# A change to a kernel

A Trainium2 kernel in raw Bass. Each change is traced through the code before it is run; then its result is given, and at the end why.

## The inputs

From the reference program:

~~~python
kernel_name = 'mk_gnn_resnorm_d1_gnn_r8_7450f4'
_drawn_inputs = setup_inputs
def setup_inputs(seed: int=0):
    np.random.seed(seed)
    _w = jnp.asarray
    def _rec_inputs():
        import jax
        import jax.numpy as jnp
        _gk = jax.random.key(seed)
        x = -0.0002117 + 1 * jax.random.normal(jax.random.fold_in(_gk, 1), (12500, 256), jnp.float32)
        src = jax.random.randint(jax.random.fold_in(_gk, 2), (200000,), 0, 12500, jnp.int32)
        dst = jnp.minimum((12500 * jax.random.uniform(jax.random.fold_in(_gk, 3), (200000,)) ** 2.0).astype(jnp.int32), 99999)
        _o = jnp.argsort(dst, stable=True)
        src = src[_o]
        dst = dst[_o]
        return (x, src, dst)
    x, src, dst = _rec_inputs()
    def _L0_gnn_setup():
        import jax, jax.numpy as jnp
        import numpy as np
        N_NODES = 12500
        N_EDGES = 200000
        D_FEAT = 256
        HIDDEN = 256
        OUT = 256
        def _glorot(key, shape):
            fan_in, fan_out = shape
            lim = np.sqrt(6.0 / (fan_in + fan_out))
            return jax.random.uniform(key, shape, jnp.float32, -lim, lim)
        def _sage_conv(x, src, dst, W_l, b_l, W_r):
            msgs = x[src]
            agg = jax.ops.segment_sum(msgs, dst, num_segments=N_NODES)
            deg = jax.ops.segment_sum(jnp.ones((src.shape[0],), x.dtype), dst, num_segments=N_NODES)
            mean = agg / jnp.maximum(deg, 1.0)[:, None]
            return mean @ W_l + b_l + x @ W_r
        key = jax.random.key(seed)
        ks = jax.random.split(key, 8)
        x = jax.random.normal(ks[0], (N_NODES, D_FEAT), jnp.float32)
        edge_index = jax.random.randint(ks[1], (2, N_EDGES), 0, N_NODES, jnp.int64)
        return {'x': x, 'edge_index': edge_index, 'W1_l': _glorot(ks[2], (D_FEAT, HIDDEN)), 'b1': jnp.zeros((HIDDEN,), jnp.float32), 'W1_r': _glorot(ks[3], (D_FEAT, HIDDEN)), 'W2_l': _glorot(ks[4], (HIDDEN, HIDDEN)), 'b2': jnp.zeros((HIDDEN,), jnp.float32), 'W2_r': _glorot(ks[5], (HIDDEN, HIDDEN)), 'W3': _glorot(ks[6], (HIDDEN, OUT)), 'b3': jnp.zeros((OUT,), jnp.float32)}
    _L0_gnn_all = _L0_gnn_setup()
    _L0_gnn_in = {k: v for k, v in _L0_gnn_all.items() if k in ('W1_l', 'b1', 'W1_r', 'W2_l', 'b2', 'W2_r', 'W3', 'b3')}
    del _L0_gnn_all
    return {'x': x, 'src': src, 'dst': dst, 'L0_gnn_W1_l': _L0_gnn_in['W1_l'], 'L0_gnn_b1': _L0_gnn_in['b1'], 'L0_gnn_W1_r': _L0_gnn_in['W1_r'], 'L0_gnn_W2_l': _L0_gnn_in['W2_l'], 'L0_gnn_b2': _L0_gnn_in['b2'], 'L0_gnn_W2_r': _L0_gnn_in['W2_r'], 'L0_gnn_W3': _L0_gnn_in['W3'], 'L0_gnn_b3': _L0_gnn_in['b3']}
def setup_inputs(seed=0):
    import zlib
    import numpy as np
    out = dict(_drawn_inputs(seed))
    spreads = {'L0_gnn_b1': (0.0, 0.1), 'L0_gnn_b2': (0.0, 0.1), 'L0_gnn_b3': (0.0, 0.1)}
    factors = {}
    for name, (base, spread) in spreads.items():
        noise = np.random.default_rng([zlib.crc32(name.encode()), seed]).standard_normal(out[name].shape)
        drawn = base * np.exp(spread * noise) if base else spread * noise
        out[name] = jnp.asarray(drawn.astype(out[name].dtype))
    for name, factor in factors.items():
        out[name] = (out[name] * factor).astype(out[name].dtype)
    return out
~~~

## The kernel

This version passes the check below. Parts that the changes do not touch are left out, as marked.

~~~python
from contextlib import ExitStack
import concourse.bass as bass
from concourse import mybir
N, E, D = 12500, 200000, 256
P = 128
WN = 125
NW = N // WN
GB = 4
R = 4
NB = (E + P - 1) // P
NT = (NB + P - 1) // P
NG = (NB + GB - 1) // GB
GT = P // GB
GP = NT * GT
FULL = E // P
TAIL = E - FULL * P
BIG = 20000.0
RW = D + 1
EPS = 1e-5
HW = 5
HB = 340
HT = (HB + P - 1) // P
HK = HT * P
T0 = HB // P
C0 = T0 * P
NC = (NT - T0) * P
G0 = HB // GB
NGG = NG - G0
KJ = (N + P - 1) // P
CD = 5
CH = WN // CD
JP = 100
CJ = CD * JP
PART = 5
PARTS = CH // PART
PW = PART * CD
SJ = 5
STEPS = JP // SJ
FG = 13
FN = FG * CD * SJ
SLOTS = 2
SW = 2 * (P + CJ)
STORE = (7, 11, 17, 19)
BANKS = 3
STAGE = 48
TAIL_GROUPS = NGG - 4 - STAGE * (HW + 1) - STEPS + 8
assert STEPS == 4 * PARTS and CD * CH == WN and 2 * FG >= CH and TAIL_GROUPS == 2
MAGIC = 12582912.0
def group_at(i):
    return NG - 1 - i // 2 if i % 2 else G0 + i // 2
def hot_end(w):
    return 4 + STAGE * (w + 1) + STAGE
def window_order():
    u0 = HB / NB
    def end(w):
        if w < HW:
            return hot_end(w) / NGG
        a, b = (max(0.0, ((w + k) / NW) ** 0.5 - u0) / (1 - u0) for k in range(2))
        return 2 * b if b <= 0.5 else 2 * (1 - a) if a >= 0.5 else 1.0
    return sorted(range(NW), key=lambda w: (end(w), w))
ORDER = window_order()
C_ID, C_RES, C_WT, C_BS, C_N = 0, P, P + WN, P + WN + NW, P + WN + NW + HW * CH
D_TRI, D_W, D_ONE, D_LAST, D_LIM, D_POS, D_RB, D_N = 0, NW, NW + 1, NW + 2, NW + 3, NW + 7, NW + 7 + NG, \
# ... lines 64 to 94 left out
ALU = mybir.AluOpType
ACT = mybir.ActivationFunctionType
F32 = mybir.dt.float32
BF16 = mybir.dt.bfloat16
I32 = mybir.dt.int32
I16 = mybir.dt.int16
AX = mybir.AxisListType
def build(nc, x, src, dst, W1l, b1, W1r, W2l, b2, W2r, W3, b3, c_f, c_s, c_win, c_node, out):
    z_dram = nc.dram_tensor("z_rows", (N, D), F32).ap()
    g_dram = nc.dram_tensor("bounds", (2, NT, GT), F32).ap()
    h_dram = nc.dram_tensor("h_cols", (NW, P, 2 * WN), F32).ap()
    a_dram = nc.dram_tensor("counts", (HW * PARTS, P, JP * PW), F32).ap()
    with ExitStack() as ctx:
        def sb(name, shape, dt=F32):
            return ctx.enter_context(nc.sbuf_tensor(name, shape, dt))
        def psum(name, shape):
            return ctx.enter_context(nc.psum_tensor(name, shape, F32))
        def sem(name):
            return ctx.enter_context(nc.semaphore(name))
        acc = sb("acc", [P, (NW + 1) * RW])
        ring = sb("ring", [P, R, GB, RW])
        scol = sb("scol", [P, NC], I32)
        dcol = sb("dcol", [P, NC], I16)
        oh = sb("oh", [P, 5, GB, WN])
        scratch = sb("scratch", [P, 2 * JP * PW + 2 * SJ * (WN + RW)])
        oh1 = sb("oh1", [P, SLOTS * SW], BF16)
        key = sb("key", [P, 2, HK])
        iota = sb("iota", [P, CJ + FN], I16)
        w1 = sb("w1", [P, 2, 2, D])
        w2 = sb("w2", [P, 2, 2 * D])
        w3 = sb("w3", [P, 2, D])
        b1c = sb("b1c", [P, 2])
        b2c = sb("b2c", [P, 2])
        one = sb("one", [1, P])
        zero = sb("zero", [P, 1])
        cf = sb("cf", [P, C_N])
        deg = sb("deg", [P, 1])
        rdeg = sb("rdeg", [P, NW])
        work = sb("work", [P, 8 * D])
        xt, mean, zb, sq, y = (work[:, a:a + n] for a, n in (
            (0, 2 * D), (2 * D, D), (3 * D, 2 * D), (6 * D, D), (7 * D, D)))
        tT = work[:, 5 * D:5 * D + 4 * WN].rearrange("p (a n) -> p a n", a=4)
        hT = sb("hT", [P, 4 * WN])
        NH = HW * CH
        tables = sb("tables", [65, NGG * 4], I32)
        tab = tables[0:1, :]
        tabh = tables[32:33, 0:2 * (NH + NW) + 1]
        win = tables[64:65, 0:NW + 1]
        eps = sb("eps", [P, 1])
        sm = sb("sm", [P, 2])
        var = sb("var", [P, 1])
        sd = sb("sd", [P, 1])
        rs = sb("rs", [P, 2])
        fbase = sb("fbase", [P, 2])
        ps4 = psum("ps4", [P, 4 * 512])
        psA, psD = ps4[:, 0:BANKS * 512], ps4[:, BANKS * 512:]
        psT = psum("psT", [P, 4 * 128])
        psY = psum("psY", [P, 2 * 512])
        psB = psum("psB", [P, 512])
        psH, psZ = psY[:, 0:512], psY[:, 512:]
# ... lines 155 to 179 left out
        u += 6
        m1 = scratch[0:NH, u:u + HB]
        u += HB
        k_lo, k_v, k_t, k_u = (scratch[:, u + k * HK:u + (k + 1) * HK] for k in range(4))
        u += 4 * HK
        k_i = k_u.bitcast(I32)
        assert u <= 2 * JP * PW + 2 * SJ * (WN + RW)
        u = o + 2832
        half = u + 2500
        src_parts = ((T0, T0 + 4), (NT - 1, NT), (T0 + 4, T0 + 8), (T0 + 8, NT - 1))
        dst_parts = ((T0, T0 + 4), (T0 + 4, T0 + 8), (T0 + 8, NT))
        ident, resid, wt, bs = (cf[:, a:a + n] for a, n in (
            (C_ID, P), (C_RES, WN), (C_WT, NW), (C_BS, NH)))
# ... lines 193 to 198 left out
                             "s_gd", "s_set", "s_zc"))
        s_ring1, s_za, s_nd = sem("s_ring1"), sem("s_za"), sem("s_nd")
        s_e0, s_e1, s_e2, s_e3, s_e4 = (sem(f"s_e{k}") for k in range(5))
        s_keys, s_keysT, s_limT, s_span, s_spanT = (
            sem(n) for n in ("s_keys", "s_keysT", "s_limT", "s_span", "s_spanT"))
        rows = [[sem(f"rows{l}_{k}") for k in range(R)] for l in range(2)]
        s_oh = [sem(f"s_oh{l}") for l in range(2)]
        s_mm = [sem(f"s_mm{l}") for l in range(2)]
        s_ad = [sem(f"s_ad{l}") for l in range(2)]
        s_gr = [sem(f"s_gr{l}") for l in range(2)]
        s_hot, s_cnt, s_bank, s_hadd, s_xused, s_fdone, s_fbase = (
            sem(n) for n in ("s_hot", "s_cnt", "s_bank", "s_hadd", "s_xused", "s_fdone", "s_fbase"))
        s_fall = [sem("s_fall0"), sem("s_fall1")]
        s_dbank = sem("s_dbank")
        s_tabh = sem("s_tabh")
        s_lin = [sem("s_lin0"), sem("s_lin1")]
        s_kept = sem("s_kept")
        s_x, s_dg, s_mean, s_T, s_tc, s_M1, s_h, s_M2, s_zb, s_z = (
            sem(n) for n in ("s_x", "s_dg", "s_mean", "s_T", "s_tc", "s_M1", "s_h", "s_M2", "s_zb", "s_z"))
        s_zd = [sem("s_zd0"), sem("s_zd1")]
        s_hd, s_hx = sem("s_hd"), sem("s_hx")
        s_x2, s_t2, s_T2, s_tc2, s_M3, s_y, s_act, s_sd, s_rs, s_o = (
            sem(n) for n in ("s_x2", "s_t2", "s_T2", "s_tc2", "s_M3", "s_y", "s_act", "s_sd", "s_rs", "s_o"))
        s_od = [sem("s_od0"), sem("s_od1")]
        credit = {s_mm[0]: 4, s_mm[1]: 4, s_ad[0]: 1, s_ad[1]: 1, s_T: 1, s_tc: 1, s_h: 1, s_z: 2,
                  s_T2: 1, s_tc2: 1, s_y: 3, s_sd: 1, s_cnt: 2, s_bank: 1, s_dbank: 1, s_kept: 32}
        def give(eng, *sems):
            for s in sems:
                eng.sem_inc(s, credit[s])
        block = ctx.enter_context(nc.Block())
        @block.sync
        def _(sp):
            def edges(a, v, t0, t1, s):
                sp.dma_start(ed_i[:, a, t0:t1, :],
                             v[t0 * P * P:t1 * P * P].rearrange("(t p e) -> p t e", p=P, e=P)).then_inc(s, 16)
            def tail(a, v, s):
                r = FULL - (NT - 1) * P
                sp.wait_ge(s_pad, a + 1)
                sp.dma_start(ed_i[0:r, a, NT - 1, :],
                             v[(NT - 1) * P * P:FULL * P].rearrange("(p e) -> p e", e=P)).then_inc(s, 16)
                sp.dma_start(ed_i[r:r + 1, a, NT - 1, 0:TAIL],
                             v[FULL * P:E].rearrange("(p e) -> p e", p=1)).then_inc(s, 16)
            edges(0, src, T0, T0 + 4, s_e0)
            sp.dma_start(cf[:], c_f).then_inc(s_k, 16)
            tail(0, src, s_e1)
            edges(0, src, T0 + 4, NT - 1, s_e2)
            edges(1, dst, 0, NT - 1, s_e3)
            tail(1, dst, s_e3)
            edges(0, src, 0, T0, s_e4)
            sp.dma_start(cs, c_s).then_inc(s_nd, 16)
            sp.dma_start(iota[:], c_node.to_broadcast([P, CJ + FN])).then_inc(s_w, 16)
            for j, w in enumerate((W1l, W1r)):
                sp.dma_start(w1[:, j], w.rearrange("(k p) n -> p k n", p=P)).then_inc(s_w, 16)
            for j, w in enumerate((W2l, W2r)):
                sp.dma_start(w2[:, :, j * D:(j + 1) * D], w.rearrange("(k p) n -> p k n", p=P)).then_inc(s_w, 16)
# ... lines 254 to 263 left out
            sp.wait_ge(s_gd, 32)
            sp.dma_start(lh, g_dram.rearrange("(o a) t g -> o a (t g)", o=1).to_broadcast([NW, 2, GP])).then_inc(s_gd, 16)
            def blocks(to, rows_dram, j0, n, s):
                sp.dma_start(to, rows_dram[j0 * P:(j0 + n) * P, :].rearrange("(j p) d -> p j d", p=P)).then_inc(s, 16)
            def last_block(to, rows_dram, j, s):
                n = min(P, N - j * P)
                sp.dma_start(to[0:n, :], rows_dram[j * P:j * P + n, :]).then_inc(s, 16)
            users = [0]
            last_use = [0, 0]
            def place(q):
                if last_use[q]:
                    sp.wait_ge(s_xused, last_use[q])
                users[0] += 1
                last_use[q] = users[0]
            def load_rows(rows_dram, t, s):
                n = min(SJ, KJ - t * SJ) - 1
                blocks(lin_x[:, t % 2, 0:n, 0:D], rows_dram, t * SJ, n, s)
                last_block(lin_x[:, t % 2, n, 0:D], rows_dram, t * SJ + n, s)
            def load_counts(w, t):
                q = t % 2
                sp.dma_start(lin_a[:, q].rearrange("p f n j -> p f (n j)"),
                             a_dram[w * PARTS:(w + 1) * PARTS, :, t * SJ * PW:(t + 1) * SJ * PW].rearrange(
                                 "f p n -> p f n")).then_inc(s_lin[q], 16)
            def load_step(rows_dram, w, t):
                place(t % 2)
                load_counts(w, t)
                load_rows(rows_dram, t, s_lin[t % 2])
            def store_part(w, f):
                n = w * PARTS + f
                sp.wait_ge(s_bank, credit[s_bank] + (n + 1) * PART)
                sp.wait_ge(s_kept, credit[s_kept] + 16 * n)
                sp.dma_start(a_dram[w * PARTS + (f + 2) % PARTS], scratch[:, n % 2 * JP * PW:(n % 2 + 1) * JP * PW]).then_inc(s_kept, 16)
            def fallback(rows_dram, t0, t1):
                for t in range(t0, t1):
                    place(t % 2)
                    load_rows(rows_dram, t, s_fall[t % 2])
            sp.wait_ge(s_set, 1)
            for f in range(PARTS):
                store_part(0, f)
            for w in range(HW):
                if w == HW - 1:
                    fallback(x, 0, 8)
                for t in range(2):
                    place(t)
                    load_rows(x, t, s_lin[t])
                sp.wait_ge(s_kept, credit[s_kept] + 16 * PARTS * (w + 1))
                for t in range(2):
                    load_counts(w, t)
                for t in range(2, STEPS):
                    load_step(x, w, t)
                    if t in STORE and w + 1 < HW:
                        store_part(w + 1, STORE.index(t))
                if w + 1 < HW:
                    store_part(w + 1, PARTS - 1)
            fallback(x, 8, STEPS)
            for q in range(2):
                sp.wait_ge(s_zd[q], 16 * (NW // 2))
            fallback(z_dram, 0, STEPS)
            for w in range(HW):
                for t in range(STEPS):
                    load_step(z_dram, w, t)
        @block.gpsimd
        def _(pool):
            pool.memset(ed_i[:, 0, NT - 1, :], 0).then_inc(s_pad, 1)
            pool.memset(ed_i[:, 1, NT - 1, :], int(BIG)).then_inc(s_pad, 1)
            pool.memset(ring[:, :, :, D:RW], 1.0).then_inc(s_ring1, 1)
            ready = 0
            for l, rows_dram in enumerate((x, z_dram)):
                if l == 1:
                    for q in range(2):
                        pool.wait_ge(s_zd[q], 16 * (NW // 2))
                for g in range(NGG):
                    slot = g % R
                    for b in range(GB):
                        if g >= R and b == 0:
                            pool.wait_ge(s_gr[l], g - R + 1)
                        if g >= R and b == GB - 1:
                            pool.wait_ge(s_gr[l], g - R + 2)
                        n = group_at(g) * GB + b
                        part = [t0 <= n // P < t1 for t0, t1 in src_parts].index(True)
                        if l == 0 and part >= ready:
                            ready = part + 1
                            pool.wait_ge(s_cp, ready)
                        pool.indirect_dma_start(
                            ring[:, slot, b, 0:D], None, rows_dram,
                            bass.IndirectOffsetOnAxis(scol[:, n - C0:n - C0 + 1], 0)).then_inc(
                                rows[l][slot], 16)
        @block.tensor
        def _(pe):
            pe.wait_ge(s_k, 16)
            def turn_tiles(a, t0, t1, bank):
                for t in range(t0, t1):
                    mm = pe.transpose(psS[:, bank, (t - t0) * P:(t - t0 + 1) * P], ed[:, a, t, :], ident[:])
                mm.then_inc(s_tp, 1)
# ... lines 358 to 386 left out
            pe.wait_ge(s_g, 5)
            pe.matmul(psS[0:NW, 1, P:P + NW], one[0:1, 0:NW], lrow, start=True, stop=True).then_inc(s_tp, 1)
            pe.wait_ge(s_g, 6)
            pe.matmul(psS[0:1, 1, 0:NGG], onec, t1[:, G0:], start=True, stop=True).then_inc(s_tp, 1)
            pe.wait_ge(s_ring1, 1)
            pe.wait_ge(s_w, 16 * 11)
            pe.wait_ge(s_set, 1)
            give(pe, s_mm[0], s_mm[1], s_T, s_T2, s_cnt)
            until = pe.alloc_register("pe_until")
            front, back = ([pe.alloc_register(f"pe_{v}{k}") for k in range(8)] for v in ("front", "back"))
            c, par, fin, turn, ga, gb = (pe.alloc_register(f"pe_{v}") for v in ("c", "par", "fin", "turn", "ga", "gb"))
            hot, bank_n, dense_n, more, at_row, fin_x, wins, lin, slot_at = (
                pe.alloc_register(f"pe_{v}") for v in ("hot", "bank_n", "dense_n", "more", "at_row", "fin_x", "wins",
                                                       "lin", "slot_at"))
            turned = pe.alloc_register("pe_turned")
            for r in (hot, bank_n, dense_n):
                pe.reg_mov(r, 1)
            for r in (fin_x, lin):
                pe.reg_mov(r, 0)
            def turn_spans():
                pe.wait_ge(s_span, 1)
                for k, (a, n) in enumerate(((0, NH), (1, NH), (2, NW), (3, NW))):
                    pe.transpose(psT[0:1, k * 128:k * 128 + n], span[0:n, a:a + 1], ident[0:n, 0:n])
                pe.matmul(psT[0:1, 127:128], span[0:NW, 4:5], onec, start=True, stop=True).then_inc(s_spanT, 1)
                pe.wait_ge(s_tabh, 1)
                pe.load([wins], tabh[0:1, 2 * (NH + NW):2 * (NH + NW) + 1])
            def next_bank():
                pe.reg_add(par, par, 512)
                pe.reg_alu(turned, par, 683, ALU.mult)
                pe.reg_alu(turned, turned, 20, ALU.logical_shift_right)
                pe.reg_alu(turned, turned, -512 * BANKS, ALU.mult)
                pe.reg_add(par, par, turned)
            def pair(l, slot, nb, later):
                W = RW if l == 0 else D
                cv = pe.snap(c, min_val=1, max_val=NG * NW + 1)
                bank = pe.snap(par, min_val=0, max_val=(BANKS - 1) * 512)
                pe.wait_ge(s_oh[l], cv)
                pe.wait_ge(s_ad[l], cv)
                for b in range(nb):
                    mm = pe.matmul(psA[0:WN, bass.ds(bank, W)], oh[:, R if later else slot, b, :],
                                   ring[:, slot, b, 0:W], start=(b == 0), stop=(b == nb - 1))
                    if b == nb - 2 and not later:
                        mm.then_inc(s_gr[l], 1)
                mm.then_inc(s_mm[l], 1)
                pe.reg_add(c, c, 1)
                next_bank()
            def four_rows(row, at):
                pe.load(row, tab[0:1, bass.ds(pe.snap(at, min_val=0, max_val=(NGG - 2) * 4), 8)])
            def row_of(i):
                return (front[0:4], back[4:8], front[4:8], back[0:4])[i]
            def chunk_row():
                pe.load([more], tabh[0:1, bass.ds(pe.snap(at_row, min_val=1, max_val=2 * (NH + NW) - 1), 1)])
                pe.reg_add(at_row, at_row, 2)
            def group(l, i, nb, builds=False):
                lo, hi = row_of(i)[1:3]
                pe.wait_ge(rows[l][i], pe.snap(turn, min_val=16, max_val=16 * GB * NGG))
                with pe.If(pe.snap(lo) < pe.snap(hi)):
                    with pe.Fori(pe.snap(lo, min_val=1, max_val=NW), pe.snap(hi, min_val=1, max_val=NW)):
                        pair(l, i, nb, 1)
                pair(l, i, nb, 0)
                if i == 0:
                    four_rows(back, gb)
                    pe.reg_add(gb, gb, -8)
                if i == 3:
                    pe.reg_add(ga, ga, 8)
                    four_rows(front, ga)
                if builds:
                    chunk_row()
            def count_blocks(n, first, to):
                hv = pe.snap(hot, min_val=1, max_val=1 << 24)
                if first:
                    pe.wait_ge(s_bank, pe.snap(bank_n, min_val=1, max_val=1 << 24))
                    pe.reg_add(bank_n, bank_n, 1)
                pe.wait_ge(s_hot, hv)
                pe.reg_add(hot, hot, 1)
                for b in range(2):
                    at = to + b * (P + CJ)
                    mm = pe.matmul(psB[:, 0:n], oh1[:, bass.ds(at, P)], oh1[:, bass.ds(at + P, n)],
                                   start=first and b == 0, stop=True, skip_group_check=True)
                mm.then_inc(s_cnt, 1)
            def chunk(n):
                count_blocks(n, True, 0)
                with pe.If(1 < pe.snap(more)):
                    with pe.Fori(1, pe.snap(more, min_val=1, max_val=HB)) as j:
                        pe.reg_alu(slot_at, j, 1, ALU.bitwise_and)
                        pe.reg_alu(slot_at, slot_at, SW, ALU.mult)
                        count_blocks(n, False, pe.snap(slot_at, min_val=0, max_val=SW))
            def dense_free():
                pe.wait_ge(s_dbank, pe.snap(dense_n, min_val=1, max_val=1 << 24))
                pe.reg_add(dense_n, dense_n, 1)
            def dense_step(l, q):
                W = RW if l == 0 else D
                if q == 0:
                    pe.reg_add(lin, lin, 48)
                if q == 0:
                    dense_free()
                pe.wait_ge(s_lin[q], pe.snap(lin, min_val=48, max_val=1 << 24))
                for k in range(SJ):
                    mm = pe.matmul(psD[0:WN, 0:W], lin_a[:, q, :, :, k].rearrange("p f n -> p (f n)"), lin_x[:, q, k, 0:W],
                                   start=(q == 0 and k == 0), stop=(q == 1 and k == SJ - 1))
                mm.then_inc(s_xused, 1)
            def fallback(l, q):
                W = RW if l == 0 else D
                pe.reg_mov(at_row, 2 * (NH + HW) + 1)
                end = pe.snap(wins, min_val=1, max_val=NW)
                if q == 0:
                    pe.reg_add(fin_x, fin_x, 32)
                pe.wait_ge(s_fall[q], pe.snap(fin_x, min_val=32, max_val=32 * STEPS))
                with pe.If(HW < end):
                    with pe.Fori(HW, end):
                        for h in range(2):
                            chunk_row()
                            chunk(FN)
                            if h == 0:
                                pe.reg_add(at_row, at_row, -2)
                        dense_free()
                        pe.wait_ge(s_bank, pe.snap(bank_n, min_val=1, max_val=1 << 24))
                        for k in range(SJ):
                            mm = pe.matmul(psD[0:WN, 0:W], few[:, k, 0:WN], lin_x[:, q, k, 0:W],
                                           start=(k == 0), stop=(k == SJ - 1))
                        mm.then_inc(s_fdone, 1)
                pe.wait_ge(s_dbank, pe.snap(dense_n, min_val=1, max_val=1 << 24))
                pe.sem_inc(s_xused, 1)
            def product2(j):
                pe.wait_ge(s_h, j)
                pe.wait_ge(s_z, j)
                for k in range(2):
                    mm = pe.matmul(psZ[0:WN, 0:D], hT[:, k * WN:(k + 1) * WN], w2[:, k, 0:D],
                                   start=(k == 0), stop=(k == 1))
                mm.then_inc(s_M2, 1)
# ... lines 517 to 539 left out
            def end1():
                product2(NW)
                product1(NW)
                product2(NW + 1)
# ... lines 544 to 556 left out
            def dense2(i):
# ... lines 558 to 560 left out
                pe.wait_ge(s_hx, i * 16 + 16)
                pe.wait_ge(s_tc2, i + 1)
                for m in range(2):
                    for k in range(2):
# ... lines 565 to 568 left out
                    mm = pe.matmul(psT[:, m * WN:(m + 1) * WN], mean[0:WN, m * P:(m + 1) * P],
                                   ident[0:WN, 0:WN], start=False, stop=True)
                mm.then_inc(s_T2, 1)
            def layer(l, dense, last):
                pe.reg_mov(ga, 0)
                pe.reg_mov(gb, 4 * (NGG - 2))
                four_rows(front, ga)
                pe.reg_mov(c, 1)
                pe.reg_mov(par, 0)
                pe.reg_mov(fin, 0)
                pe.reg_mov(turn, 16 * GB)
                pe.reg_mov(at_row, 1)
                def finish(until):
                    with pe.If(pe.snap(fin) < pe.snap(until)):
                        with pe.Fori(pe.snap(fin, min_val=0, max_val=NW - 1),
                                     pe.snap(until, min_val=0, max_val=NW)) as i:
                            dense(i)
                        pe.reg_mov(fin, until)
                def finish_one(until):
                    with pe.If(pe.snap(fin) < pe.snap(until)):
                        dense(pe.snap(fin, min_val=0, max_val=NW - 1))
                        pe.reg_add(fin, fin, 1)
                def one_group(i, builds=False):
                    group(l, i, GB, builds)
                    if i == R - 1:
                        pe.reg_add(turn, turn, 16 * GB)
                def four(builds=False, dense=False, general=()):
                    for i in range(4):
                        one_group(i, builds and i % 2 == 1)
                        if dense and i % 2 == 0:
                            dense_step(l, i // 2)
                        if builds and i % 2:
                            chunk(CJ)
                        if i % 2:
                            finish_one(row_of(i)[3])
                        if i in general:
                            fallback(l, general.index(i) % 2)
                if l == 0:
                    for i in range(4):
                        one_group(i)
                    turn_spans()
                    chunk_row()
                    chunk(CJ)
                    with pe.Fori(0, STAGE // 4):
                        four(builds=True)
                    with pe.Fori(1, HW):
                        chunk_row()
                        chunk(CJ)
                        with pe.Fori(0, STAGE // 4 - STEPS // 2):
                            four(builds=True)
                        with pe.Fori(0, STEPS // 2):
                            four(builds=True, dense=True)
                    with pe.Fori(0, 2):
                        four(general=(0, 1, 2, 3))
                    with pe.Fori(0, STEPS // 2):
                        four(dense=True)
                else:
                    with pe.Fori(0, STEPS // 2):
                        four(general=(1, 3))
                    with pe.Fori(0, HW):
                        with pe.Fori(0, STAGE // 4 - STEPS // 2):
                            four()
                        with pe.Fori(0, STEPS // 2):
                            four(dense=True)
                with pe.Fori(0, STEPS // 4 + (1 if l else -2)):
                    four(general=(0, 1, 2, 3) if l == 0 else ())
                for i in range(TAIL_GROUPS):
                    one_group(i % R)
                    if i % 2:
                        finish_one(row_of(i % R)[3])
# ... lines 639 to 645 left out
        def _(v):
            done = [0]
            def link(*instructions):
                for ins in instructions:
                    ins.then_inc(s_v, 1)
                done[0] += len(instructions)
                v.wait_ge(s_v, done[0])
# ... lines 653 to 656 left out
            T = NT - 1
# ... lines 658 to 734 left out
            OH = GB * WN
# ... lines 736 to 769 left out
            def next_bank():
                v.reg_add(par, par, 512)
                v.reg_alu(turned, par, 683, ALU.mult)
                v.reg_alu(turned, turned, 20, ALU.logical_shift_right)
                v.reg_alu(turned, turned, -512 * BANKS, ALU.mult)
                v.reg_add(par, par, turned)
            def add_product(l, cv=None):
                W = RW if l == 0 else D
# ... lines 778 to 785 left out
            def step(w):
                v.reg_add(c, c, 1)
                next_bank()
                v.reg_mov(wq, wp)
                v.reg_mov(wp, w)
            def four_rows(row, at):
                v.load(row, tab[0:1, bass.ds(v.snap(at, min_val=0, max_val=(NGG - 2) * 4), 8)])
            def row_of(i):
                return (front[0:4], back[4:8], front[4:8], back[0:4])[i]
# ... lines 795 to 805 left out
            def chunk_row():
                v.load([hb, more], tabh[0:1, bass.ds(v.snap(at_row, min_val=0, max_val=2 * (NH + NW) - 2), 2)])
                v.reg_add(at_row, at_row, 2)
            def group(l, i, nb, builds=False):
                first, lo, hi, _ = row_of(i)
                with v.If(v.snap(lo) < v.snap(hi)):
                    v.reg_mov(need, c)
                    with v.Fori(v.snap(lo, min_val=1, max_val=NW - 1),
                                v.snap(hi, min_val=1, max_val=NW)) as w:
                        mark_groups(l, i, nb, w, 1, v.snap(need, min_val=1, max_val=NG * NW + 2) + 2)
                        add_product(l)
                        step(w)
                        v.reg_add(need, c, 1)
                cv = v.snap(c, min_val=1, max_val=NG * NW + 1)
                mark_groups(l, i, nb, v.snap(first, min_val=0, max_val=NW - 1), 0, cv)
                if i == 0:
                    four_rows(back, gb)
                if i == 3:
                    v.reg_add(ga, ga, 8)
                    four_rows(front, ga)
                if builds:
                    chunk_row()
                add_product(l, cv)
                step(first)
                if i == 3:
                    v.reg_add(gb, gb, -8)
# ... lines 832 to 842 left out
            def chunk(n, base, table):
                mark_blocks(n, base, table, 0)
                with v.If(1 < v.snap(more)):
                    with v.Fori(1, v.snap(more, min_val=1, max_val=HB)) as j:
                        v.reg_alu(slot_at, j, 1, ALU.bitwise_and)
                        v.reg_alu(slot_at, slot_at, SW, ALU.mult)
                        to = v.snap(slot_at, min_val=0, max_val=SW)
                        v.wait_ge(s_cnt, v.snap(hot, min_val=1, max_val=1 << 24))
                        mark_blocks(n, base, table, to)
            def hot_chunk():
                chunk(CJ, bs[:, bass.ds(v.snap(at_base, min_val=0, max_val=NH - 1), 1)], 0)
                v.reg_add(at_base, at_base, 1)
            def counted():
                v.wait_ge(s_cnt, v.snap(hot, min_val=1, max_val=1 << 24) + credit[s_cnt] - 1)
# ... lines 857 to 875 left out
            def keep_few(h):
                counted()
                v.tensor_copy(few[:, :, h * FG * CD:(h + 1) * FG * CD].rearrange("p j (g d) -> p j g d", d=CD),
                              psB[:, 0:FN].rearrange("p (g j d) -> p j g d", g=FG, d=CD)).then_inc(s_bank, 1)
            def add_hot(l, w):
                W = RW if l == 0 else D
                at = acc[0:WN, bass.ds(w * RW, W)]
                v.reg_add(hadd, hadd, 1)
                v.wait_ge(s_ad[l], v.snap(c, min_val=1, max_val=NG * NW + 2))
                v.tensor_tensor(at, psD[0:WN, 0:W], at, ALU.add).then_inc(s_hadd, 1)
                v.wait_ge(s_hadd, v.snap(hadd, min_val=1, max_val=1 << 24))
                v.sem_inc(s_dbank, 1)
            def fallback_start():
                v.reg_add(fb, fb, 1)
                v.memset(fbase[:, 1:2], float(HW * CH * CJ)).then_inc(s_fbase, 1)
                v.wait_ge(s_kept, credit[s_kept] + 16 * (HW * PARTS - 1))
            def fallback(l):
                v.reg_mov(at_row, 2 * (NH + HW))
                end = v.snap(wins, min_val=1, max_val=NW)
                v.wait_ge(s_fbase, v.snap(fb, min_val=1, max_val=1 << 24))
                v.tensor_copy(fbase[:, 0:1], fbase[:, 1:2]).then_inc(s_fbase, 1)
                v.reg_add(fb, fb, 1)
                v.wait_ge(s_fbase, v.snap(fb, min_val=1, max_val=1 << 24))
                v.tensor_scalar(fbase[:, 1:2], fbase[:, 1:2], float(CD * SJ), None, ALU.add).then_inc(s_fbase, 1)
                v.reg_add(fb, fb, 1)
                with v.If(HW < end):
                    with v.Fori(HW, end) as w:
                        for h in range(2):
                            chunk_row()
                            chunk(FN, fbase[:, 0:1], CJ)
                            if h == 0:
                                v.reg_add(at_row, at_row, -2)
                            v.reg_add(fb, fb, 1)
                            v.tensor_scalar(fbase[:, 0:1], fbase[:, 0:1], float(CJ * (CH - FG if h else FG)), None,
                                            ALU.add).then_inc(s_fbase, 1)
                            v.wait_ge(s_fbase, v.snap(fb, min_val=1, max_val=1 << 24))
                            keep_few(h)
                        v.reg_add(fdone, fdone, 1)
                        v.wait_ge(s_fdone, v.snap(fdone, min_val=1, max_val=1 << 24))
                        add_hot(l, w)
                v.reg_add(xdone, xdone, 1)
            def sums():
                return v.snap(at_tile, min_val=0, max_val=(NW - 1) * RW)
            def next_range(i):
                v.load([at_tile], win[0:1, bass.ds(i + 1, 1)])
# ... lines 921 to 932 left out
            def inverse(j):
                v.wait_ge(s_sd, j)
                q = j & 1
                if not isinstance(q, int):
                    q = v.snap(q)
                v.reciprocal(rs[0:WN, bass.ds(q, 1)], sd[0:WN, :]).then_inc(s_rs, 1)
            def dense2(i):
                at = sums()
                v.wait_ge(s_ad[1], v.snap(c, min_val=1, max_val=NG * NW + 2))
                v.wait_ge(s_T2, i + 1)
                v.tensor_scalar(mean[0:WN, :], acc[0:WN, bass.ds(at, D)],
                                rdeg[0:WN, bass.ds(i, 1)], None, ALU.mult).then_inc(s_t2, 1)
                next_range(i)
                with v.If(i > 1):
                    inverse(i)
# ... lines 948 to 959 left out
                def finish(until):
                    with v.If(v.snap(fin) < v.snap(until)):
                        with v.Fori(v.snap(fin, min_val=0, max_val=NW - 1),
                                    v.snap(until, min_val=0, max_val=NW)) as i:
                            dense(i)
                        v.reg_mov(fin, until)
                def finish_one(until):
                    with v.If(v.snap(fin) < v.snap(until)):
                        dense(v.snap(fin, min_val=0, max_val=NW - 1))
                        v.reg_add(fin, fin, 1)
                def four(builds=False, w=None, general=()):
                    for i in range(4):
                        group(l, i, GB, builds and i % 2 == 1)
                        if builds and i % 2:
                            keep_counts()
                            hot_chunk()
                        if i % 2:
                            finish_one(row_of(i)[3])
                        if i in general:
                            fallback(l)
                    if w is not None:
                        v.reg_add(xdone, xdone, 2)
                        v.wait_ge(s_xused, v.snap(xdone, min_val=1, max_val=1 << 24))
                        add_hot(l, v.snap(w, min_val=0, max_val=HW - 1))
# ... lines 984 to 1037 left out
            def clear(a, b):
                act.copy(acc[:, a:b], zero[:].to_broadcast([P, b - a])).then_inc(s_za, 1)
            def load_x(i, q, s):
                act.dma_start(xt[0:WN, q * D:(q + 1) * D], x[ORDER[i] * WN:(ORDER[i] + 1) * WN, :]).then_inc(s, 16)
            def store(i, made, dram, landed):
                act.wait_ge(made, i + 1)
                act.dma_start(dram[ORDER[i] * WN:(ORDER[i] + 1) * WN, :],
                              zb[0:WN, (i % 2) * D:(i % 2 + 1) * D]).then_inc(landed[i % 2], 16)
# ... lines 1046 to 1061 left out
            def copy_t(i):
                act.wait_ge(s_T, credit[s_T] + i + 1)
                act.copy(tT.rearrange("p a n -> p (a n)"), psT[:, 0:4 * WN]).then_inc(s_tc, 1)
                if i + 1 < NW:
                    load_x(i + 1, 0, s_x)
            def keep_z(j):
                act.wait_ge(s_M2, j + 1)
                if j >= 2:
                    act.wait_ge(s_zd[j % 2], 16 * (j // 2))
                act.copy(zb[0:WN, (j % 2) * D:(j % 2 + 1) * D], psZ[0:WN, 0:D]).then_inc(s_zb, 1)
                act.copy(acc[0:WN, ORDER[j] * RW:ORDER[j] * RW + D],
                         zero[0:WN, :].to_broadcast([WN, D])).then_inc(s_z, 1)
                store(j, s_zb, z_dram, s_zd)
            def relu_h(i):
                act.wait_ge(s_M1, i + 1)
                if i >= 1:
                    act.wait_ge(s_hd, 16 * i)
                for m in range(2):
                    ins = act.activation(hT[:, m * WN:(m + 1) * WN], psH[:, m * WN:(m + 1) * WN], ACT.Relu,
                                         bias=b1c[:, m:m + 1])
                ins.then_inc(s_h, 1)
            def keep_h(i):
                act.wait_ge(s_h, credit[s_h] + i + 1)
                act.dma_start(h_dram[i], hT[:, 0:2 * WN]).then_inc(s_hd, 16)
            def load_h(i):
                act.dma_start(hT[:, i % 2 * 2 * WN:(i % 2 + 1) * 2 * WN], h_dram[i]).then_inc(s_hx, 16)
# ... lines 1088 to 1107 left out
            def link(ins):
                linked[0] += 1
                ins.then_inc(s_act, 1)
                act.wait_ge(s_act, linked[0])
# ... lines 1112 to 1123 left out
            def norm(j):
                act.wait_ge(s_rs, j + 1)
                if j >= 2:
                    act.wait_ge(s_od[j % 2], 16 * (j // 2))
                act.activation(zb[0:WN, (j % 2) * D:(j % 2 + 1) * D], y[0:WN, :], ACT.Copy,
                               scale=rs[0:WN, j % 2:j % 2 + 1]).then_inc(s_o, 1)
                store(j, s_o, out, s_od)
# ... lines 1131 to 1149 left out
_INS = ["x", "src", "dst", "L0_gnn_W1_l", "L0_gnn_b1", "L0_gnn_W1_r", "L0_gnn_W2_l", "L0_gnn_b2",
        "L0_gnn_W2_r", "L0_gnn_W3", "L0_gnn_b3"]
def kernel(**inputs):
# ... lines 1153 to 1157 left out
    for name in _INS:
        a = np.ascontiguousarray(inputs[name])
        arrays[f"in_{name}"] = a
        args.append(nc.dram_tensor(f"in_{name}", a.shape, mybir.dt.from_np(a.dtype), kind="ExternalInput").ap())
    for i, a in enumerate(constants()):
        arrays[f"c_{i}"] = a
        args.append(nc.dram_tensor(f"c_{i}", a.shape, mybir.dt.from_np(a.dtype), kind="ExternalInput").ap())
    args.append(nc.dram_tensor("out_0", (N, D), F32, kind="ExternalOutput").ap())
# ... lines 1166 to 1169 left out
~~~

## The check

Each version is built for the chip and then run in the instruction-level simulator with its race detector on. The run must end, and the outputs must be finite and agree with the reference within bounds. A version can fail by a data race, a semaphore race, a deadlock, NaN or inf, wrong values, a read of memory that it has not written, or a refusal by the build. The simulator fills memory that was never written with NaN and refuses most reads of bytes that still belong to an earlier tile.

## Change 1, to the kernel above

~~~diff
--- before.py
+++ after.py
@@ -50,6 +50,11 @@
     return NG - 1 - i // 2 if i % 2 else G0 + i // 2
 def hot_end(w):
     return 4 + STAGE * (w + 1) + STAGE
+LEAD = (R - 1) * GB * RW
+def own_group(l, w, k):
+    return (40 if l else 4 + STAGE) + STAGE * w + 8 + 20 * k + 19
+def own_groups(l):
+    return [own_group(l, w, k) for w in range(HW) for k in range(2)]
 def window_order():
     u0 = HB / NB
     def end(w):
@@ -112,7 +117,10 @@
         def sem(name):
             return ctx.enter_context(nc.semaphore(name))
         acc = sb("acc", [P, (NW + 1) * RW])
-        ring = sb("ring", [P, R, GB, RW])
+        rows_all = sb("ring", [P, R * GB + 1, RW])
+        ring = rows_all[:, 0:R * GB, :].rearrange("p (r b) n -> p r b n", b=GB)
+        rows_flat = rows_all.rearrange("p q n -> p (q n)")
+        own = rows_all[:, R * GB, :]
         scol = sb("scol", [P, NC], I32)
         dcol = sb("dcol", [P, NC], I16)
         oh = sb("oh", [P, 5, GB, WN])
@@ -125,7 +133,6 @@
         w3 = sb("w3", [P, 2, D])
         b1c = sb("b1c", [P, 2])
         b2c = sb("b2c", [P, 2])
-        one = sb("one", [1, P])
         zero = sb("zero", [P, 1])
         cf = sb("cf", [P, C_N])
         deg = sb("deg", [P, 1])
@@ -136,16 +143,14 @@
         tT = work[:, 5 * D:5 * D + 4 * WN].rearrange("p (a n) -> p a n", a=4)
         hT = sb("hT", [P, 4 * WN])
         NH = HW * CH
-        tables = sb("tables", [65, NGG * 4], I32)
+        tables = sb("tables", [97, NGG * 4], I32)
         tab = tables[0:1, :]
         tabh = tables[32:33, 0:2 * (NH + NW) + 1]
         win = tables[64:65, 0:NW + 1]
+        picks = tables[96:97, 0:4 * P].rearrange("o (w k e) -> o w k e", w=2, k=2)
         eps = sb("eps", [P, 1])
-        sm = sb("sm", [P, 2])
-        var = sb("var", [P, 1])
-        sd = sb("sd", [P, 1])
-        rs = sb("rs", [P, 2])
-        fbase = sb("fbase", [P, 2])
+        smalls = sb("smalls", [P, 8])
+        sm, var, sd, rs, fbase = (smalls[:, a:a + n] for a, n in ((0, 2), (2, 1), (3, 1), (4, 2), (6, 2)))
         ps4 = psum("ps4", [P, 4 * 512])
         psA, psD = ps4[:, 0:BANKS * 512], ps4[:, BANKS * 512:]
         psT = psum("psT", [P, 4 * 128])
@@ -183,6 +188,8 @@
         k_lo, k_v, k_t, k_u = (scratch[:, u + k * HK:u + (k + 1) * HK] for k in range(4))
         u += 4 * HK
         k_i = k_u.bitcast(I32)
+        one = scratch[0:1, u:u + P]
+        u += P
         assert u <= 2 * JP * PW + 2 * SJ * (WN + RW)
         u = o + 2832
         half = u + 2500
@@ -202,6 +209,9 @@
         s_keys, s_keysT, s_limT, s_span, s_spanT = (
             sem(n) for n in ("s_keys", "s_keysT", "s_limT", "s_span", "s_spanT"))
         rows = [[sem(f"rows{l}_{k}") for k in range(R)] for l in range(2)]
+        s_own = [[sem(f"s_own{l}_{k}") for k in range(2)] for l in range(2)]
+        s_led = sem("s_led")
+        s_picks = [sem(f"s_picks{k}") for k in range(2)]
         s_oh = [sem(f"s_oh{l}") for l in range(2)]
         s_mm = [sem(f"s_mm{l}") for l in range(2)]
         s_ad = [sem(f"s_ad{l}") for l in range(2)]
@@ -221,7 +231,7 @@
             sem(n) for n in ("s_x2", "s_t2", "s_T2", "s_tc2", "s_M3", "s_y", "s_act", "s_sd", "s_rs", "s_o"))
         s_od = [sem("s_od0"), sem("s_od1")]
         credit = {s_mm[0]: 4, s_mm[1]: 4, s_ad[0]: 1, s_ad[1]: 1, s_T: 1, s_tc: 1, s_h: 1, s_z: 2,
-                  s_T2: 1, s_tc2: 1, s_y: 3, s_sd: 1, s_cnt: 2, s_bank: 1, s_dbank: 1, s_kept: 32}
+                  s_T2: 1, s_tc2: 1, s_y: 3, s_sd: 1, s_cnt: 2, s_bank: 1, s_dbank: 1, s_kept: 32, s_led: 1}
         def give(eng, *sems):
             for s in sems:
                 eng.sem_inc(s, credit[s])
@@ -288,6 +298,39 @@
                 place(t % 2)
                 load_counts(w, t)
                 load_rows(rows_dram, t, s_lin[t % 2])
+            pick = [sp.alloc_register(f"sp_pick{k}") for k in range(8)]
+            def load_picks(l, w):
+                m = l * HW + w
+                for k in range(2):
+                    n = group_at(own_group(l, w, k)) * GB
+                    sp.dma_start(picks[:, m % 2, k, :], src[n * P:(n + 1) * P].rearrange("(o e) -> o e", o=1)).then_inc(
+                        s_picks[m % 2], 16)
+            def own_rows(rows_dram, l, w, t):
+                m = l * HW + w
+                k, s = (0, t - 2) if t < 10 else (1, t - 11)
+                if not 0 <= s < 8:
+                    return
+                if s == 0 and k == 0:
+                    sp.wait_ge(s_picks[m % 2], 32 * (m // 2 + 1))
+                if s == 0 and k == 1:
+                    sp.wait_ge(s_gr[l], own_group(l, w, 0) + 1)
+                elif s == 0 and w > 0:
+                    sp.wait_ge(s_gr[l], own_group(l, w - 1, 1) + 1)
+                elif s == 0 and l > 0:
+                    sp.wait_ge(s_gr[0], own_group(0, HW - 1, 1) + 1)
+                for e in range(s * 16, s * 16 + 16, 8):
+                    sp.load(pick, picks[:, m % 2, k, e:e + 8])
+                    for j in range(8):
+                        sp.dma_start(own[e + j:e + j + 1, 0:D],
+                                     rows_dram[bass.ds(sp.snap(pick[j], min_val=0, max_val=N - 1), 1), :]).then_inc(
+                                         s_own[l][k], 16)
+            def own_ready(l, w, t):
+                if t not in (9, STEPS - 1):
+                    return
+                k = t // 10
+                sp.wait_ge(s_own[l][k], 16 * P * (w + 1))
+                sp.wait_ge(s_gr[l], own_group(l, w, k) - R + 1)
+                sp.sem_inc(s_led, 1)
             def store_part(w, f):
                 n = w * PARTS + f
                 sp.wait_ge(s_bank, credit[s_bank] + (n + 1) * PART)
@@ -298,6 +341,8 @@
                     place(t % 2)
                     load_rows(rows_dram, t, s_fall[t % 2])
             sp.wait_ge(s_set, 1)
+            give(sp, s_led)
+            load_picks(0, 0)
             for f in range(PARTS):
                 store_part(0, f)
             for w in range(HW):
@@ -311,6 +356,10 @@
                     load_counts(w, t)
                 for t in range(2, STEPS):
                     load_step(x, w, t)
+                    if t == 2 and w + 1 < HW:
+                        load_picks(0, w + 1)
+                    own_rows(x, 0, w, t)
+                    own_ready(0, w, t)
                     if t in STORE and w + 1 < HW:
                         store_part(w + 1, STORE.index(t))
                 if w + 1 < HW:
@@ -318,15 +367,20 @@
             fallback(x, 8, STEPS)
             for q in range(2):
                 sp.wait_ge(s_zd[q], 16 * (NW // 2))
+            load_picks(1, 0)
             fallback(z_dram, 0, STEPS)
             for w in range(HW):
                 for t in range(STEPS):
                     load_step(z_dram, w, t)
+                    if t == 2 and w + 1 < HW:
+                        load_picks(1, w + 1)
+                    own_rows(z_dram, 1, w, t)
+                    own_ready(1, w, t)
         @block.gpsimd
         def _(pool):
             pool.memset(ed_i[:, 0, NT - 1, :], 0).then_inc(s_pad, 1)
             pool.memset(ed_i[:, 1, NT - 1, :], int(BIG)).then_inc(s_pad, 1)
-            pool.memset(ring[:, :, :, D:RW], 1.0).then_inc(s_ring1, 1)
+            pool.memset(rows_all[:, :, D:RW], 1.0).then_inc(s_ring1, 1)
             ready = 0
             for l, rows_dram in enumerate((x, z_dram)):
                 if l == 1:
@@ -334,8 +388,9 @@
                         pool.wait_ge(s_zd[q], 16 * (NW // 2))
                 for g in range(NGG):
                     slot = g % R
-                    for b in range(GB):
-                        if g >= R and b == 0:
+                    lead = int(g in own_groups(l))
+                    for b in range(lead, GB):
+                        if g >= R and b == lead:
                             pool.wait_ge(s_gr[l], g - R + 1)
                         if g >= R and b == GB - 1:
                             pool.wait_ge(s_gr[l], g - R + 2)
@@ -399,6 +454,9 @@
                 pe.alloc_register(f"pe_{v}") for v in ("hot", "bank_n", "dense_n", "more", "at_row", "fin_x", "wins",
                                                        "lin", "slot_at"))
             turned = pe.alloc_register("pe_turned")
+            lead, body, led, turn3 = (pe.alloc_register(f"pe_{v}") for v in ("lead", "body", "led", "turn3"))
+            pe.reg_mov(lead, LEAD)
+            pe.reg_mov(led, 1)
             for r in (hot, bank_n, dense_n):
                 pe.reg_mov(r, 1)
             for r in (fin_x, lin):
@@ -423,8 +481,11 @@
                 pe.wait_ge(s_oh[l], cv)
                 pe.wait_ge(s_ad[l], cv)
                 for b in range(nb):
+                    row = ring[:, slot, b, 0:W]
+                    if slot == R - 1 and b == 0:
+                        row = rows_flat[:, bass.ds(pe.snap(lead, min_val=LEAD, max_val=R * GB * RW), W)]
                     mm = pe.matmul(psA[0:WN, bass.ds(bank, W)], oh[:, R if later else slot, b, :],
-                                   ring[:, slot, b, 0:W], start=(b == 0), stop=(b == nb - 1))
+                                   row, start=(b == 0), stop=(b == nb - 1))
                     if b == nb - 2 and not later:
                         mm.then_inc(s_gr[l], 1)
                 mm.then_inc(s_mm[l], 1)
@@ -439,7 +500,7 @@
                 pe.reg_add(at_row, at_row, 2)
             def group(l, i, nb, builds=False):
                 lo, hi = row_of(i)[1:3]
-                pe.wait_ge(rows[l][i], pe.snap(turn, min_val=16, max_val=16 * GB * NGG))
+                pe.wait_ge(rows[l][i], pe.snap(turn3 if i == R - 1 else turn, min_val=16, max_val=16 * GB * NGG))
                 with pe.If(pe.snap(lo) < pe.snap(hi)):
                     with pe.Fori(pe.snap(lo, min_val=1, max_val=NW), pe.snap(hi, min_val=1, max_val=NW)):
                         pair(l, i, nb, 1)
@@ -577,6 +638,7 @@
                 pe.reg_mov(par, 0)
                 pe.reg_mov(fin, 0)
                 pe.reg_mov(turn, 16 * GB)
+                pe.reg_mov(turn3, 16 * GB)
                 pe.reg_mov(at_row, 1)
                 def finish(until):
                     with pe.If(pe.snap(fin) < pe.snap(until)):
@@ -592,8 +654,24 @@
                     group(l, i, GB, builds)
                     if i == R - 1:
                         pe.reg_add(turn, turn, 16 * GB)
-                def four(builds=False, dense=False, general=()):
+                        pe.reg_add(turn3, turn3, 16 * GB)
+                def lead_row(j):
+                    pe.reg_alu(body, j, 205, ALU.mult)
+                    pe.reg_alu(lead, body, 205, ALU.add)
+                    pe.reg_alu(body, body, 10, ALU.logical_shift_right)
+                    pe.reg_alu(lead, lead, 10, ALU.logical_shift_right)
+                    pe.reg_alu(body, body, -1, ALU.mult)
+                    pe.reg_add(lead, lead, body)
+                    pe.reg_add(led, led, lead)
+                    pe.reg_alu(body, lead, -16, ALU.mult)
+                    pe.reg_add(turn3, turn3, body)
+                    pe.wait_ge(s_led, pe.snap(led, min_val=1, max_val=4 * HW + 1))
+                    pe.reg_alu(lead, lead, R * GB * RW - LEAD, ALU.mult)
+                    pe.reg_add(lead, lead, LEAD)
+                def four(builds=False, dense=False, general=(), j=None):
                     for i in range(4):
+                        if dense and i == R - 1:
+                            lead_row(j)
                         one_group(i, builds and i % 2 == 1)
                         if dense and i % 2 == 0:
                             dense_step(l, i // 2)
@@ -603,6 +681,8 @@
                             finish_one(row_of(i)[3])
                         if i in general:
                             fallback(l, general.index(i) % 2)
+                    if dense:
+                        pe.reg_mov(lead, LEAD)
                 if l == 0:
                     for i in range(4):
                         one_group(i)
@@ -616,20 +696,20 @@
                         chunk(CJ)
                         with pe.Fori(0, STAGE // 4 - STEPS // 2):
                             four(builds=True)
-                        with pe.Fori(0, STEPS // 2):
-                            four(builds=True, dense=True)
+                        with pe.Fori(0, STEPS // 2) as j:
+                            four(builds=True, dense=True, j=j)
                     with pe.Fori(0, 2):
                         four(general=(0, 1, 2, 3))
-                    with pe.Fori(0, STEPS // 2):
-                        four(dense=True)
+                    with pe.Fori(0, STEPS // 2) as j:
+                        four(dense=True, j=j)
                 else:
                     with pe.Fori(0, STEPS // 2):
                         four(general=(1, 3))
                     with pe.Fori(0, HW):
                         with pe.Fori(0, STAGE // 4 - STEPS // 2):
                             four()
-                        with pe.Fori(0, STEPS // 2):
-                            four(dense=True)
+                        with pe.Fori(0, STEPS // 2) as j:
+                            four(dense=True, j=j)
                 with pe.Fori(0, STEPS // 4 + (1 if l else -2)):
                     four(general=(0, 1, 2, 3) if l == 0 else ())
                 for i in range(TAIL_GROUPS):
~~~

### Trace

1. The diff in order.
 - `LEAD`, `own_group`, `own_groups`: pick two groups per hot window and layer.
 - `ring` becomes a view of `rows_all` [P, 17, 257]; `rows_flat` and `own` (17th row) are new.
 - `one` moves into `scratch`; `tables` grows to 97 partitions and holds `picks`; `sm`, `var`, `sd`, `rs`, `fbase` become slices of `smalls`.
 - Semaphores `s_own` (4), `s_led`, `s_picks` (2); credit 1 for `s_led`.
 - SP gets `load_picks`, `own_rows`, `own_ready`.
 - The gpsimd memset covers all 17 rows; the gather skips b=0 in own groups.
 - PE gets `lead`, `body`, `led`, `turn3`, `lead_row`; `pair` reads b=0 of slot 3 through `rows_flat`.

2. Constants: NB=1563, NG=391, G0=85, NGG=306, NW=100, STEPS=20, RW=257, LEAD=3084, R*GB*RW=4112. The last read 4112+257=4369 equals 17*257, so `bass.ds(lead, W)` stays inside the row for W=257 and 256. `own` is columns 4112..4368, and 3084 is slot 3, b=0. Addresses agree.

3. Do the SP and gpsimd group numbers match the PE loop?
 - Layer 0: 4 + 48 groups, then per window 8 plain groups and ten dense fours. Slot 3 of dense four j is 60+48w+4j+3. `own_group(0,w,k)` = 79+48w+20k, so 79 is j=4 and 99 is j=9.
 - w=4: 244 groups, 8 general, dense from 252; j=4 gives 271, j=9 gives 291, as in the function.
 - Layer 1: 40 general, then 48+48w+4j+3; j=4 gives 67, j=9 gives 87; the function gives 67+48w+20k.
 - All are 3 mod 4, so slot 3 is right.

4. `lead_row`: lead = ((205j+205)>>10) - ((205j)>>10).
 - j=0: 0. j=4: 1025>>10=1 minus 820>>10=0 gives 1. j=5: 1-1=0. j=9: 2050>>10=2 minus 1845>>10=1 gives 1.
 - `lead` becomes 4112 or 3084; `pe.reg_mov(lead, LEAD)` restores it after the four.
 - `pair` snaps it at each use, and `later` pairs of the same group see the same value.

5. Does the row wait still count? Slot 3 of an own group gets three gathers, 48 instead of 64. `turn3` loses 16 in `lead_row` just before that group's wait and keeps the deficit. At group 79 the wait is 20*64-16=1264, exactly what twenty groups less one gather give. Next slot 3: 1264+64=1328. Layer 1 resets it, with its own `rows[1]`. The other slots keep `turn`.

6. gpsimd with lead=1: the wait `b == lead` still asks `s_gr >= g-R+1` before b=1, and b=3 asks one more. The slot's older reads remain covered.

7. Are the data right? `own[e]` takes row src[n*P+e], n=group_at(g)*4. Group 79 is odd: 390-39=351, n=1404, edges from 179712, within 200000. The gather used `scol[:, n-C0]`; its building transpose is left out, but `ed[:, a, t, :]` holds 128 edges per row, so the transposed column is those same edges. The ones column at 256 of `own` comes from the widened memset, which PE waits for with `s_ring1`.

8. Are `picks` read before they land, or overwritten while read?
 - m = l*5+w, slot m%2. m=0 lands before the wait `32*(m//2+1)`=32. m=1: slot 1, 32. m=5 (layer 1 start): slot 1 after m=1,3: 96. m=6: slot 0 after 0,2,4: 128. Both DMAs of a pair must land for 32.
 - The next window's pick goes to the other slot at t==2. Slot 0 is rewritten at w=1, t=2, after window 0's `sp.load`s on the same engine, whose registers have been consumed by issued DMAs.

9. Is `own` rewritten while PE reads it? k=1 begins at t=11 after `s_gr[l] >= own_group(l,w,0)+1`, i.e. 80 for group 79. That increment sits on the b=2 matmul of the last pair. The Trainium skill's TensorE page says matmuls complete in program order, so b=0 has finished. k=0 of a later window waits on the previous k=1; layer 1 w=0 waits on `s_gr[0] >= 292`. All reuses are guarded.

10. Does PE read before arrival? There are 128 DMAs per fill, 16 rows over eight steps (t=2..9 or 11..18). `own_ready` waits `16*P*(w+1)`=2048 for w=0, the full sum, as the skill's DMA page requires of completion counts. Only then does `s_led` rise; PE waits for `led`=2 at j=4. The final `led` is 1+20=21, matching the credit plus twenty increments. One engine increments `s_led`, so no competing increment meets a wait.

11. Could SP and PE wait on each other?
 - t=9: SP waits `s_gr >= 76`, group 75 (j=3), which needs dense steps up to 7, already issued. PE then uses steps 8 and 9, also issued, before asking for `s_led`.
 - t=11: SP waits for group 79 before storing part 1 of the next window. Up to then vector has kept at most 14 counts, in part 2, whose buffer was part 0's and was stored at t=7. Part 3 first needs part 1's store at count 16, at j=5.
 - t=19: SP waits for group 95 (j=8), needing steps up to 17 and part 2's store at t=17. Both precede.
 - w=1, t=2 waits for group 99, whose steps 18, 19 and `s_led` have all been supplied.
 - Layer 1 at w=1 waits for group 87 likewise. No cycle appears.

12. SBUF bytes per partition, since the edit is squeezing:
 - acc 103828, ring 17476, scol 5632, dcol 2816, oh 10000, scratch 35280, oh1 5024, key 3072, iota 1650, w1 4096, w2 4096, w3 2048, cf 1912, rdeg 400, work 8192, hT 2000, tables 4896, smalls 32, five little ones 28.
 - The sum is 212478. The skill's SBUF page leaves about 208 KiB, 212992. Rounding each tensor to 32 bytes adds roughly 260, still below. It fits narrowly; more tensors in left-out lines would matter, but the printed declarations look complete.

13. `one` in `scratch`: appended past the former end of the setup layout, so it takes columns no earlier name in that layout held; the assert checks the end, though the starting offset is left out. Its printed use, the `lrow` matmul, precedes `s_set`, after which counts and `lin_x` reuse `scratch`. Its memset and any later use are in left-out lines and cannot be judged. No printed layer line uses `one`.

14. Legality: one-row HWDGE copies with a register-held DRAM row are plain copies without a cast; the moving operand is one contiguous fp32 row at a 4-byte address. Four more PE registers and eight on SP are modest; the exact register limit is not stated. `smalls` slices occupy separate columns.

15. Weighed: no race, missed count or cycle was found. The riskiest new access is PE's read of `own` through `rows_flat`, closed by `sp.wait_ge(s_own[l][k], 16 * P * (w + 1))` followed by `s_led`, with reuse closed by `s_gr`. Remaining doubt lies in the tight SBUF sum, register use and the moved `one`. The forecast is a pass.

Verdict before the run: it passes the check (chance of passing: 77 in 100).

### Result

The version was refused by the build.

~~~text
negative_wait: it waits on a semaphore against a negative constant, or a register that may be negative, for which a chip waits for ever: leave such a wait out: ['PE_PE_pe_led_snap_29822', 'PE_PE_pe_led_snap_31363', 'PE_PE_pe_led_snap_34321', 'PE_PE_pe_turn3_snap_28217', 'PE_PE_pe_turn3_snap_28690', 'PE_PE_pe_turn3_snap_29277', 'PE_PE_pe_turn3_snap_29827', 'P
loaded_wait: it waits on a semaphore against a value that is loaded from memory and that nothing bounds; a chip waits for ever on a negative one: load it with value_load(min_val=, max_val=), which asserts them, or wait against max(value, 0): ['PE_PE_pe_led_snap_29822', 'PE_PE_pe_led_snap_31363', 'PE_PE_pe_led_snap_34321', 'PE_PE_pe_turn3_snap_28217', 'PE_PE_pe_turn3_snap_28690', 'PE_PE_pe_turn3_snap_29277', 'PE_PE_pe_turn3_snap_29827', 'P
~~~

## Trying a fix

Both printed lines of the message, negative_wait and loaded_wait, name snaps of `pe_led` and `pe_turn3` on PE; both lists are cut after a `P`, so further names are unseen. `lead_row` forms `lead` by adding `body` after `pe.reg_alu(body, body, -1, ALU.mult)`, then adds `lead` to `led`. It multiplies by -16 and adds that `body` to `turn3`. At run time `lead` is 0 or 1 and `turn3` stays positive, but the build has no bound for these register sums; that it counts them as loaded is likely the same loss of range. One cure is to give the waits registers moved only by nonnegative constants, as `turn` is. Here `turn3` starts at 0 and gains 48 or 64 before its wait: group 79 gives 19*64+48 = 1264. `led` gains 1 under a branch. The negative products left feed addresses or the branch, and SP's new waits are positive constants.

~~~diff
--- before.py
+++ after.py
@@ -639,5 +639,5 @@
                 pe.reg_mov(fin, 0)
                 pe.reg_mov(turn, 16 * GB)
-                pe.reg_mov(turn3, 16 * GB)
+                pe.reg_mov(turn3, 0)
                 pe.reg_mov(at_row, 1)
                 def finish(until):
@@ -651,9 +651,10 @@
                         dense(pe.snap(fin, min_val=0, max_val=NW - 1))
                         pe.reg_add(fin, fin, 1)
-                def one_group(i, builds=False):
+                def one_group(i, builds=False, counted=False):
+                    if i == R - 1 and not counted:
+                        pe.reg_add(turn3, turn3, 16 * GB)
                     group(l, i, GB, builds)
                     if i == R - 1:
                         pe.reg_add(turn, turn, 16 * GB)
-                        pe.reg_add(turn3, turn3, 16 * GB)
                 def lead_row(j):
                     pe.reg_alu(body, j, 205, ALU.mult)
@@ -663,7 +664,9 @@
                     pe.reg_alu(body, body, -1, ALU.mult)
                     pe.reg_add(lead, lead, body)
-                    pe.reg_add(led, led, lead)
-                    pe.reg_alu(body, lead, -16, ALU.mult)
-                    pe.reg_add(turn3, turn3, body)
+                    pe.reg_add(turn3, turn3, 16 * (GB - 1))
+                    with pe.If(0 < pe.snap(lead)):
+                        pe.reg_add(led, led, 1)
+                    with pe.If(pe.snap(lead) < 1):
+                        pe.reg_add(turn3, turn3, 16)
                     pe.wait_ge(s_led, pe.snap(led, min_val=1, max_val=4 * HW + 1))
                     pe.reg_alu(lead, lead, R * GB * RW - LEAD, ALU.mult)
@@ -673,5 +676,5 @@
                         if dense and i == R - 1:
                             lead_row(j)
-                        one_group(i, builds and i % 2 == 1)
+                        one_group(i, builds and i % 2 == 1, dense)
                         if dense and i % 2 == 0:
                             dense_step(l, i // 2)
~~~

Every write to `led` and `turn3` is now a constant move or the addition of a positive constant, the form that `turn` and `bank_n` already use, so neither wait can inherit a negative or unbounded value. The counts are the same as in the trace: 1264 at group 79, then 1328. New risks are two more branches in each dense four and a fault hidden by the early refusal, such as the moved `one` or the new SP loads. A pass is somewhat likelier than not. Chance of passing: 68 in 100.

The patched version passed the check.

The pass confirms that both waits build and that the run meets the check's bounds; the patched version was not run on a chip. The patch only quiets the check: both forms wait for the same values at run time, such as 1264 and then 1328 in `turn3`, and the patch changes only how the registers reach them, so that the build can see that they are not negative. No order, overlap or part of the change is given up. Two branches per dense four are added. That the message's "loaded" reflects a lost range remains an inference, as does the need for each hunk, none having run alone. No other printed wait needs mending.

## Why change 1 failed

The rule comes from the message: a register used in a wait must not be one that may be negative, and correct run-time values do not satisfy it. The bounds declared on the snaps, `min_val=1` and `min_val=16`, did not satisfy it either.

Before the change, PE's waited counters, such as `turn`, `lin` and `dense_n`, were set to non-negative constants and only added to. In the printed lines of that kernel the negative terms ended in `par`, `gb` and `at_row`, which are used as addresses.

On a chip. The build refuses this version, so no program exists and nothing reaches a chip.

The trace in hindsight. What steps 4 and 5 state is true; they went wrong by omission. Both checked only the resulting values and assumed that a right value at run time is enough for a wait operand. Neither asked whether the sign of the register could be bounded from its instructions, although the two multiplies by negative constants stood in the printed code.

Step 14 examined operand legality for copies and the matmul row but not the new wait values. Step 15 then placed the remaining doubt in the SBUF sum, register use and the moved `one`, and its forecast of a pass was false.

The counts themselves hold on recount: the group numbers, 1264, the final 21 and the SBUF sum of 212478 bytes. The patched version keeps the rest of the change as it was, so no other part of it fails this check.

To carry over. When a change computes a semaphore wait value in registers, check every term that flows into it for a negative constant or a subtraction, and whether its sign can be bounded from the instructions alone; in this case correct run-time values and the `min_val` on `snap` did not satisfy the build.
